# A change to a kernel

A Trainium2 kernel in raw Bass for eight cores. Each change is traced through the code before it is run; then its result is given, and at the end why.

## The inputs

From the reference program:

~~~python
kernel_name = 'mk_adj_preln_d4_adj_r2_31f38f'
~~~

The reference program's inputs, by name, type and shape, before any split over the cores:

~~~text
x: float32 [8, 1024, 64]
adj: float32 [1024, 1024]
L0_gnn_H: float32 [1024, 64]
L0_gnn_W: float32 [64, 64]
L0_gnn_W_ind: float32 [64, 64]
L0_gnn_a_node: float32 [64]
L0_gnn_a_gn: float32 [64]
L0_gnn_a_ge: float32 [64]
L0_gnn_fcW: float32 [64, 128]
L0_gnn_fcb: float32 [128]
L0_gnn_av: float32 [128]
L1_gnn_intervention_value: float32 [1, 64]
L1_gnn_W1: float32 [64, 128]
L1_gnn_b1: float32 [64]
L1_gnn_W2: float32 [64, 64]
L1_gnn_b2: float32 [64]
L2_gnn_Wh: float32 [8, 64, 128]
L2_gnn_bh: float32 [8, 128]
L2_gnn_W_out: float32 [1024, 64]
L2_gnn_b_out: float32 [64]
L3_gnn_W: float32 [64, 64]
~~~

## The kernel

This version passes the check below. Parts that the changes do not touch are left out, as marked.

~~~python
from contextlib import ExitStack
import numpy as np
import concourse.bass as bass
from concourse import mybir
B, N, F = 8, 1024, 64
E = 64
P = 128
T = N // P
TT = T // 2
HALF = N // 2
HEADS, HID = 8, 128
EPS = 1e-5
# ... lines 13 to 17 left out
ROWS = P // HEADS
GROUPS = N // ROWS
BLOCKS = GROUPS // 2
QUADS = 2
CAP = 64
COLS = QUADS * CAP
EACH = ROWS // TT
OCTS = BLOCKS // 8
# ... lines 26 to 36 left out
W1_COLS = dict(w1a=P, w1b=P, w2=P, w2t=P, w3t=P, b1=1, b2=1, b2_row=F, iv=F, b_out=F,
               wh_t=HEADS * P, wh=HEADS * HID, w_out=HEADS * F, bh=HEADS)
class Steps:
    def __init__(self, eng, sem):
        self.eng, self.sem, self.n = eng, sem, 0
    def did(self, ins):
        ins.then_inc(self.sem, 1)
        self.n += 1
    def wait(self):
        self.eng.wait_ge(self.sem, self.n)
# ... lines 47 to 55 left out
def half(par):
    return slice(par * F, (par + 1) * F)
def gnn_stack(nc, x, adj_t, adj_n, w0, w1, out):
    life = ExitStack()
    in_use = []
    def sb(name, shape, dt=fp32, scope=life):
        return scope.enter_context(nc.sbuf_tensor(name, shape, dt))
# ... lines 63 to 65 left out
    def sems(prefix, names):
        return {n: sem(f"{prefix}_{n}") for n in names.split()}
# ... lines 68 to 71 left out
    with life:
        ps = life.enter_context(nc.psum_tensor("ps", [P, 8, HALF], fp32))
        bank = [ps[:, i, :] for i in range(8)]
# ... lines 75 to 78 left out
        ident = sb("ident", [P, P])
        eps_col = sb("eps_col", [P, 1])
        one_col = sb("one_col", [P, 1])
        ones = sb("ones", [P, P])
# ... lines 83 to 87 left out
        adj16 = sb("adj16", [P, T, N], bf16)
        adjT = sb("adjT", [P, T, N])
        r2 = sb("r2", [P, T, F])
# ... lines 91 to 93 left out
        dinv = sb("dinv", [P, T])
        late = [adj16[:, i, :].bitcast(fp32) for i in range(T)]
        x3, hn3, z3, own3, res = (a.rearrange("p (t f) -> p t f", f=F) for a in late[:5])
        hT3, o3 = late[5:7]
        odd_n = sb("odd_n", [P, T])
# ... lines 99 to 104 stand in the diff
            return col[:, :].unsqueeze(2).to_broadcast([P, T, F])
        LN = "added stats var centred rooted inverse normal transposed ready"
        def ln_vector(eng, s, n=0, added=0, adds=(), between=None, to=xs, hn=hn, counted=0):
            for i, (tiles, rows, arrived) in enumerate(adds or [(slice(0, T), None, None)] * (n >= counted)):
                if arrived is not None:
                    eng.wait_ge(*arrived)
                if rows is not None:
                    nc.vector.tensor_tensor(to[:, tiles, :], xs[:, tiles, :], rows, ALU.add).then_inc(s["added"], 1)
                    eng.wait_ge(s["added"], added + i + 1)
                for t in range(tiles.start, tiles.stop):
                    nc.vector.bn_stats(ln_six[:, t, :], to[:, t, :]).then_inc(s["stats"], 1)
            if n >= counted:
                eng.wait_ge(s["stats"], (n + 1 - counted) * T)
# ... lines 118 to 134 left out
        def ln_scalar(eng, s, n=0):
# ... lines 136 to 149 left out
        def ln_tensor(eng, s, b, n=0, hn=hn):
# ... lines 151 to 155 left out
        def ln_transposed(eng, s, b, n=0, hT=hT):
            eng.wait_ge(s["transposed"], n + 1)
            nc.scalar.activation(hT[:, :], bank[b], ACT.Copy).then_inc(s["ready"], 1)
        def other_entries(eng, junk, q, done):
            if q >= 2:
                eng.wait_ge(done, q - 1)
            nc.vector.scalar_tensor_tensor(junk[:, q % 2, :], adjT[:, q, :], 0.0, adjT[:, q, :], ALU.not_equal,
                                           ALU.not_equal, accum_out=odd_n[:, q:q + 1]).then_inc(done, 1)
# ... lines 164 to 201 left out
        deg4, rdegT, indT, gT, mixT, cT, m1 = (sb(n, [P, HALF], scope=l0) for n in
# ... lines 203 to 208 left out
        CHUNK = 2
        x_in, w0a_in, w0_in, w1_in = (sem(n) for n in ("x_in", "w0a_in", "w0_in", "w1_in"))
        adj_in = [sem(f"adj_in{i}") for i in range(T // CHUNK)]
        k_ = sems("l0", "const zero zeroed ones own_v mask_t count mask_x ranks rank_out counted cnt_out slots_chosen weights "
                        "proj proj_s "
                        "s none_t none_n mask_n alpha_max top_p top_row top_n top_v alpha_exp alpha_t alpha_ts agg agg_out agg_exp g_f "
# ... lines 215 to 221 stand in the diff
        def slot_sums(part, par):
            b = bank[4] if par == 0 else bank[(3, 6)[part]]
# ... lines 224 to 227 left out
        def columns_of(tt):
            return slice(tt * P, (tt + 1) * P)
# ... lines 230 to 238 left out
        def more_tensor(eng):
            for i in range(E - SLOTS):
                eng.wait_ge(m_["chosen"], i + 1)
# ... lines 242 to 246 left out
                mm.then_inc(m_["gathered"], 1)
# ... lines 248 to 253 left out
        def more_vector(eng):
# ... lines 255 to 257 left out
            for i in range(E - SLOTS):
                k = SLOTS + i
                nc.vector.tensor_scalar(selx[:, :], rank[:, :], float(k + 1), None, ALU.is_equal)\
                    .then_inc(m_["chosen"], 1)
                eng.wait_ge(m_["gathered"], i + 1)
# ... lines 263 to 283 left out
                for par in range(2):
                    nc.vector.scalar_tensor_tensor(of_half(xz[:, :, :], par), of_half(xd[:, :, :], par), 1.0,
                                                   got_more(par)[:, :, 0:F], ALU.add, ALU.add).then_inc(m_["z"], 1)
# ... lines 287 to 294 left out
        with nc.Block() as block:
            @block.sync
            def _(eng):
# ... lines 298 to 300 left out
                for i in range(T // CHUNK):
                    s = slice(i * CHUNK, (i + 1) * CHUNK)
                    eng.dma_start(adjT[:, s, :], adj_t[:, s, :]).then_inc(adj_in[i], 16)
                eng.dma_start(w1_s[:, :], w1).then_inc(w1_in, 16)
# ... lines 305 to 307 left out
            def _(eng):
                nc.gpsimd.memset(ident[:, :], 0.0).then_inc(k_["zero"], 1)
                nc.gpsimd.memset(ones[:, :], 1.0).then_inc(k_["ones"], 1)
                nc.gpsimd.memset(eps_col[:, :], EPS).then_inc(k_["const"], 1)
                eng.wait_ge(k_["zero"], 1)
                eng.affine_select(out=ident[:, :], in_=ident[:, :], compare_op=ALU.not_equal, fill=1.0,
                                  base=0, pattern=[[-1, P]], channel_multiplier=1).then_inc(k_["const"], 1)
# ... lines 315 to 318 left out
                for mask in (tri, tri2, ones2):
                    nc.gpsimd.memset(mask[:, :], 1.0).then_inc(k_["zero"], 1)
                eng.wait_ge(k_["zero"], 4)
                for mask in (tri, tri2):
                    eng.affine_select(out=mask[:, :], in_=mask[:, :], compare_op=ALU.is_ge, fill=0.0,
                                      base=0, pattern=[[1, P]], channel_multiplier=-1).then_inc(k_["zeroed"], 1)
                eng.affine_select(out=ones2[:, 0:E], in_=ones2[:, 0:E], compare_op=ALU.is_ge, fill=0.0,
                                  base=E - 1, pattern=[[0, E]], channel_multiplier=-1).then_inc(k_["zeroed"], 1)
                eng.wait_ge(k_["zeroed"], 2)
                for mask in (tri2, ones2):
                    eng.affine_select(out=mask[:, E:P], in_=mask[:, E:P], compare_op=ALU.is_ge, fill=0.0,
                                      base=-E, pattern=[[0, E]], channel_multiplier=1).then_inc(k_["const"], 1)
# ... lines 331 to 340 left out
                nc.gpsimd.tensor_scalar(NN[:, :, :], NN[:, :, :], NEG_EDGE, None, ALU.add).then_inc(k_["none_n"], 1)
                eng.wait_ge(k_["beta"], 1)
                def blend(t):
                    eng.wait_ge(k_["diff"], t + 1)
                    nc.gpsimd.tensor_tensor(dd[:, t % RING, :, :], dd[:, t % RING, :, :],
                                            beta[:, t, :].unsqueeze(2).to_broadcast([P, SLOTS, F]), ALU.mult)\
                        .then_inc(k_["blended"], 1)
                def weigh(t):
                    eng.wait_ge(k_["wgt"], 1)
                    eng.wait_ge(k_["elu"], t + 1)
                    nc.gpsimd.tensor_tensor(ee[:, t, :, :], ee[:, t, :, :],
                                            wgt[:, t, :].unsqueeze(2).to_broadcast([P, SLOTS, F]), ALU.mult)\
# ... lines 353 to 361 stand in the diff
                    blend(t)
                    weigh(t - 2)
# ... lines 364 to 367 left out
            def _(eng):
                def unread(n):
                    for _ in range(n):
                        nc.tensor.matmul(bank[7][:, 0:P], ones[:, :], ones[:, :], start=True, stop=True)
                eng.wait_ge(k_["ones"], 1)
                unread(18)
                eng.wait_ge(k_["const"], FIRST_CONST)
                ln_tensor(eng, ln0, 4)
                unread(3)
# ... lines 377 to 379 left out
                eng.wait_ge(w0a_in, 16)
                for tt in range(TT):
# ... lines 382 to 387 stand in the diff
                eng.wait_ge(k_["mask_t"], 1)
                nc.tensor.matmul(bank[6], ones2[:, :], MT[:, :], start=True, stop=True).then_inc(k_["count"], 1)
# ... lines 390 to 394 left out
                for i, mask in enumerate((MT, MX)):
                    for tt in range(TT):
                        mm = nc.tensor.matmul(bank[4][:, i * T + 2 * tt:i * T + 2 * tt + 2], mask[:, columns_of(tt)],
                                              ones2[:, 0:P:E], start=True, stop=True)
                mm.then_inc(k_["counted"], 1)
                def degrees(i):
                    eng.wait_ge(adj_in[i], 16)
                    for a in range(CHUNK):
                        for par in range(2):
                            at = (2 * a + par) * 32
                            mm = nc.tensor.matmul(bank[5][at:at + 32, :], ones[:, 0:32],
                                                  adjT[:, CHUNK * i + a, par * HALF:(par + 1) * HALF],
                                                  start=i == 0, stop=i == T // CHUNK - 1)
                    if i == T // CHUNK - 1:
                        mm.then_inc(k_["deg"], 1)
                def neighbours(q):
                    if q % CHUNK == 0:
                        eng.wait_ge(adj_in[q // CHUNK], 16)
# ... lines 413 to 424 stand in the diff
                    tt, par = divmod(j, 2)
                    for d in range(2):
# ... lines 427 to 437 stand in the diff
                            for par in range(2):
                                mm = nc.tensor.matmul(slot_sums(part, par)[:, tt, k, :], sel[half(par), k, columns_of(tt)],
                                                      G[half(par), :, F + part], start=True, stop=True)
                    return mm
                def gathered(t):
                    tt, par = divmod(t, 2)
                    if t >= 2:
                        eng.wait_ge(k_["z"], t - 1)
                    for k in range(SLOTS):
                        dst = bank[2 * par + k // 5][:, k % 5 * F:(k % 5 + 1) * F]
                        for j in range(3):
                            mm = nc.tensor.matmul(dst, sel[half(par), k, columns_of(tt)], G[half(par), j, 0:F],
                                                  start=j == 0, stop=j == 2)
                    mm.then_inc(k_["gathered"], 1)
# ... lines 452 to 456 left out
                nc.tensor.transpose(bank[6][0:F, 0:P], he[:, :], ident[:, :]).then_inc(k_["heT_p"], 1)
# ... lines 458 to 463 left out
                gathered(1)
                need = more_flag(eng)
                eng.wait_ge(k_["tanh"], 1)
                nc.tensor.matmul(bank[6][:, 2 * P:2 * P + E], c["av"], th_e[:, 0:E], start=True, stop=True)
# ... lines 468 to 488 stand in the diff
                    mm = nc.tensor.matmul(bank[5][half(par), columns_of(tt)], rdeg[:, j:j + 1].to_broadcast([P, F]),
# ... lines 490 to 496 stand in the diff
                        eng.wait_ge(k_["gT"], tt - 1)
                    eng.wait_ge(k_["weighed"], 2 * tt + 2)
                    b = bank[(6, 5)[tt % 2]]
                    for k in range(SLOTS + 1):
                        for par in range(2):
                            t = 2 * tt + par
                            rows = ee[:, t, k, :] if k < SLOTS else extra[:, t, :]
                            mm = nc.tensor.matmul(b[half(par), 0:P], rows, ident[:, :], start=k == 0, stop=k == SLOTS)
# ... lines 505 to 509 left out
                eng.wait_ge(k_["ind_out"], 1)
                for par in range(2):
                    nc.tensor.matmul(bank[(4, 7)[par]], c["fc"][:, par * P:(par + 1) * P], indT[:, :],
                                     start=True, stop=True).then_inc(k_["ind_pre"], 1)
# ... lines 514 to 516 left out
                def before_mix(tt):
                    eng.wait_ge(k_["gT"], tt + 1)
                    if tt >= 1:
                        eng.wait_ge(k_["tanh_g"], tt)
                    for par in range(2):
                        mm = nc.tensor.matmul(bank[7][:, columns_of(par)], c["fc"][:, par * P:(par + 1) * P],
                                              gT[:, columns_of(tt)], start=True, stop=True)
                    mm.then_inc(k_["pre"], 1)
                def difference(tt):
                    eng.wait_ge(k_["tanh_g"], tt + 1)
                    if tt >= 1:
                        eng.wait_ge(k_["dif_tanh"], tt)
                    for par in range(2):
                        mm = nc.tensor.matmul(bank[4][half(par), columns_of(tt)], c["av"][:, 0:F], th_g[:, par, :],
                                              start=False, stop=True, skip_group_check=True)
# ... lines 532 to 538 stand in the diff
                for par in range(2):
                    nc.tensor.matmul(bank[4][half(par), :], nav[:, :], th_i[:, par, :], start=True, stop=False,
                                     skip_group_check=True)
                before_mix(1)
# ... lines 543 to 557 stand in the diff
                eng.wait_ge(k_["const"], FIRST_CONST)
                ln_scalar(eng, ln0)
                nc.scalar.preload_act_table(ACT.Exp)
# ... lines 561 to 573 left out
                eng.wait_ge(k_["top_v"], 1)
# ... lines 575 to 581 left out
                nc.scalar.activation(heT[:, :], bank[6][0:F, 0:P], ACT.Copy).then_inc(k_["heT_v"], 1)
# ... lines 583 to 587 left out
                def slot_exp(t):
                    eng.wait_ge(k_["z"], t + 1)
                    nc.scalar.activation(ee[:, t, :, :], zz[:, t % RING, :, :], ACT.Exp, bias=neg_one[:, :])\
# ... lines 591 to 602 stand in the diff
                if_more(eng, need, more_scalar)
                eng.wait_ge(k_["rdeg_p"], 1)
                nc.scalar.activation(rdegT[:, :], bank[5], ACT.Copy).then_inc(k_["rdeg_s"], 1)
                slot_exp(3)
                slot_exp(4)
                def group_out(tt):
                    eng.wait_ge(k_["summed"], tt + 1)
                    nc.scalar.activation(gT[:, columns_of(tt)], bank[(6, 5)[tt % 2]][:, 0:P], ACT.Identity,
                                         bias=neg_one[:, :]).then_inc(k_["gT"], 1)
                def group_tanh(tt):
                    eng.wait_ge(k_["pre"], tt + 1)
                    if tt >= 1:
                        eng.wait_ge(k_["dif"], tt)
                    nc.scalar.activation(th_g[:, :, :].rearrange("p a n -> p (a n)"), bank[7][:, 0:2 * P], ACT.Tanh,
                                         bias=c["fcb"]).then_inc(k_["tanh_g"], 1)
                def share(tt):
                    eng.wait_ge(k_["dif"], tt + 1)
                    nc.scalar.activation(cT[:, columns_of(tt)], bank[4][:, columns_of(tt)], ACT.Tanh, scale=0.5)\
                        .then_inc(k_["dif_tanh"], 1)
                group_out(0)
                for par in range(2):
                    eng.wait_ge(k_["ind_pre"], par + 1)
                    nc.scalar.activation(th_i[:, par, :], bank[(4, 7)[par]], ACT.Tanh, bias=c["fcb"])\
                        .then_inc(k_["ind_tanh"], 1)
# ... lines 627 to 642 left out
            def _(eng):
# ... lines 644 to 670 left out
                nc.vector.tensor_reduce(mrow[0:1, :, :], bank[5][0:1, 0:P].rearrange("p (a e) -> p e a", a=2).unsqueeze(1)
                                        .to_broadcast([1, 2, E, 2]), X, ALU.max).then_inc(k_["top_row"], 1)
# ... lines 673 to 676 left out
                nc.vector.tensor_copy(namax[:, :], bank[5][:, P:P + 1]).then_inc(k_["top_v"], 1)
                eng.wait_ge(k_["mask_x"], 1)
                eng.wait_ge(k_["ranks"], 1)
                nc.vector.tensor_tensor(rank[:, :], bank[7], MX[:, :], ALU.mult).then_inc(k_["rank_out"], 1)
                eng.wait_ge(k_["rank_out"], 1)
# ... lines 682 to 735 left out
                def diff(t):
                    eng.wait_ge(k_["gathered"], t + 1)
                    if t >= RING:
                        eng.wait_ge(k_["z"], t - RING + 1)
                    nc.vector.tensor_tensor(
                        by_bank(dd, t % RING), hW[:, t, 0:F].unsqueeze(1).unsqueeze(1).to_broadcast([P, 2, 5, F]),
                        slots_of(t), ALU.subtract).then_inc(k_["diff"], 1)
                def shifted(t):
                    eng.wait_ge(k_["blended"], t + 1)
                    if t >= RING:
                        eng.wait_ge(k_["elu"], t - RING + 1)
                    nc.vector.scalar_tensor_tensor(by_bank(zz, t % RING), by_bank(dd, t % RING), 1.0, slots_of(t),
                                                   ALU.add, ALU.add).then_inc(k_["z"], 1)
                def linear(t):
                    eng.wait_ge(k_["elu_exp"], t + 1)
# ... lines 751 to 759 stand in the diff
                eng.wait_ge(k_["none_n"], 1)
                eng.wait_ge(k_["se"], 1)
                nc.vector.tensor_tensor(sc[:, :, :], NN[:, :, :],
                                        bank[6][:, 2 * P:2 * P + E].unsqueeze(1).to_broadcast([P, T, E]),
                                        ALU.min).then_inc(k_["scored"], 1)
                st.did(nc.vector.tensor_copy(aggx[:, F + 1:F + 2], bank[6][:, 3 * P:3 * P + 1]))
                shifted(0)
# ... lines 767 to 792 left out
                def apart(tt):
                    cols = columns_of(tt)
                    eng.wait_ge(k_["gT"], tt + 1)
                    st.did(nc.vector.tensor_tensor(m1[:, cols], indT[:, cols], gT[:, cols], ALU.subtract))
                def group_mix(tt):
                    cols = columns_of(tt)
                    eng.wait_ge(k_["dif_tanh"], tt + 1)
                    st.wait()
                    st.did(nc.vector.scalar_tensor_tensor(m1[:, cols], cT[:, cols], -1.0, m1[:, cols], ALU.add, ALU.mult))
                    st.wait()
                    nc.vector.scalar_tensor_tensor(mixT[:, cols], m1[:, cols], -0.5, gT[:, cols], ALU.mult, ALU.add)\
                        .then_inc(k_["mixed"], 1)
# ... lines 805 to 811 stand in the diff
                def degree_inverse():
                    eng.wait_ge(k_["deg_t"], 1)
                    got = bank[5].rearrange("p (t j a r) -> p t j a r", t=TT, j=2, a=2)[:, :, :, :, 0]
                    to = deg[:, :].rearrange("p (t a) -> p t a", a=2)
                    st.did(nc.vector.tensor_copy(to, got[:, :, 0, :]))
                    st.wait()
                    st.did(nc.vector.tensor_tensor(to, to, got[:, :, 1, :], ALU.add))
                    st.wait()
                    st.did(nc.vector.tensor_scalar(rdeg[:, :], deg[:, :], 1.0, None, ALU.max))
                    st.wait()
# ... lines 822 to 831 stand in the diff
                eng.wait_ge(k_["ind"], 1)
                eng.wait_ge(k_["rdeg_s"], 1)
                nc.vector.tensor_tensor(indT[:, :], bank[7], rdegT[:, :], ALU.mult).then_inc(k_["ind_out"], 1)
                linear(3)
                shifted(5)
                diff(6)
                linear(4)
                diff(7)
                shifted(6)
                linear(5)
                shifted(7)
                eng.wait_ge(k_["ind_out"], 1)
# ... lines 844 to 857 left out
                eng.wait_ge(k_["stats"], T)
        l0.close()
        retire_semaphores()
        l2 = ExitStack()
        OT = sb("OT", [P, HEADS, HALF], scope=l2)
        adjM = sb("adjM", [P, T, N], bf16, scope=l2)
        Sel = sb("Sel", [P, T * 2 * OCTS, CAP, 8], bf16, scope=l2)
        rep = sb("rep", [P, T, HEADS, ROWS], bf16, scope=l2)
        pos = sb("pos", [P, T * GROUPS], bf16, scope=l2)
        gsum = sb("gsum", [P, 1], scope=l2)
# ... lines 868 to 874 stand in the diff
        gsq = OT[:, 0, :]
        anyf = OT[:, 1, :].rearrange("p (q g) -> p q g", q=T)
# ... lines 877 to 900 stand in the diff
                    for tt in (2 * a, 2 * a + 1):
                        mm = nc.tensor.matmul(rows_in[a][:, tt % 2 * P:(tt % 2 + 1) * P], src[:, tt * P:(tt + 1) * P],
                                              weight, start=True, stop=True)
                    mm.then_inc(v_["vnat"], 1)
                def neighbour_sum(qs, a):
                    for q in qs:
                        for par in range(2):
                            at = par * HALF + a * HALF // 2
                            mm = nc.tensor.matmul(hid_in[a][half(par), :], hn[:, q, :], adjT[:, q, at:at + HALF // 2],
                                                  start=False, stop=q == T - 1, skip_group_check=True)
                    return mm
                for step in range(MAX_STEPS):
# ... lines 913 to 915 left out
                    else:
                        eng.wait_ge(v_["w12_out"], 3)
                        src, w_own, w_sum = hidT, w12[:, 0:P], w12[:, P:2 * P]
                    for a in range(2):
                        if step > 0:
                            eng.wait_ge(v_["hid_out"], 2 * (step - 1) + a + 1)
                        in_rows(src, w_sum, a)
                        nc.tensor.matmul(hid_in[a], w_own, src[:, a * HALF // 2:(a + 1) * HALF // 2],
                                         start=True, stop=False, skip_group_check=True)
# ... lines 925 to 930 stand in the diff
                                             start=quad == 0, stop=False, skip_group_check=True)
                            for back in range(1, TT):
                                mm = nc.tensor.matmul(bank[3][:, (q0 + back) * GROUPS:q1 * GROUPS], ones16[:, :],
                                                      anyb[:, q0:q1 - back, :], start=False, stop=quad == QUADS - 1 and back == TT - 1,
                                                      skip_group_check=True)
                        mm.then_inc(v_["pos"], 1)
                    for part in range(2):
                        eng.wait_ge(v_["v"], 2 * step + part + 1)
                        for a in range(2):
                            mm = neighbour_sum(range(part * TT, (part + 1) * TT), a)
                            if part == 1:
                                mm.then_inc(v_["hid"], 1)
                for a in range(2):
                    eng.wait_ge(v_["hid_out"], 2 * (MAX_STEPS - 1) + a + 1)
                    in_rows(hidT, w["w2t"], a)
            @block.scalar
# ... lines 947 to 961 stand in the diff
                    for q in range(3 * step, min(3 * step + 3, T)):
                        for par in range(2):
                            rows = adjT[:, q, par * HALF:(par + 1) * HALF]
                            nc.scalar.activation(adjM[:, q, par * HALF:(par + 1) * HALF]
                                                 .rearrange("p (b t r) -> p b t r", t=TT, b=BLOCKS),
                                                 rows.rearrange("p (t b r) -> p b t r", t=TT, b=BLOCKS), ACT.Identity,
                                                 bias=far_col[:, :], scale=FAR).then_inc(v_["mask"], 1)
                    eng.wait_ge(v_["w12_out"], 3)
                    for a in range(2):
                        eng.wait_ge(v_["hid"], 2 * step + a + 1)
                        nc.scalar.activation(hidT[:, a * HALF // 2:(a + 1) * HALF // 2], hid_in[a], ACT.Relu,
                                             bias=(b12 if step else w["b1"])[:, :]).then_inc(v_["hid_out"], 1)
            @block.gpsimd
            def _(eng):
                nc.gpsimd.memset(far_col[:, :], -FAR).then_inc(v_["far"], 1)
                nc.gpsimd.memset(ones16[:, :], 1.0).then_inc(v_["far"], 1)
                nc.gpsimd.memset(Gbd[:, :, :], 0.0).then_inc(v_["zero"], 1)
# ... lines 979 to 995 stand in the diff
                                            ALU.max, apply_absolute_value=True).then_inc(v_["any_"], 1)
                def v_out(step):
                    for a in range(2):
                        eng.wait_ge(v_["vnat"], 2 * step + a + 1)
                        got = rows_in[a].rearrange("p (t f) -> p t f", f=F)
                        to = hn[:, a * TT:(a + 1) * TT, :]
                        if step == 0:
                            nc.vector.tensor_copy(to, got).then_inc(v_["v"], 1)
                        else:
                            eng.wait_ge(v_["w12_out"], 3)
                            nc.vector.tensor_tensor(to, got, b12_row[:, :].unsqueeze(1).to_broadcast([P, TT, F]),
                                                    ALU.add).then_inc(v_["v"], 1)
# ... lines 1008 to 1010 left out
                eng.wait_ge(v_["any_"], T)
                nc.vector.tensor_scalar(anyb[:, :, :], anyf[:, :, :], 0.0, None, ALU.is_gt).then_inc(v_["anyb"], 1)
                v_out(1)
                eng.wait_ge(v_["anyb"], 1)
                eng.wait_ge(v_["pos"], 1)
                nc.vector.tensor_tensor(pos[:, :], bank[3], anyb[:, :, :].rearrange("p q g -> p (q g)"), ALU.mult)\
                    .then_inc(v_["posm"], 1)
                eng.wait_ge(v_["posm"], 1)
                FIRST = 36
                def choose(ks):
                    for k in ks:
                        nc.vector.tensor_scalar(Sel[:, :, k, :], pos[:, :].rearrange("p (o b) -> p o b", b=8),
                                                float(k + 1), None, ALU.is_equal)\
                            .then_inc(v_["chosen"], 1)
# ... lines 1025 to 1027 left out
                nc.vector.tensor_tensor(xs[:, :, :], xs[:, :, :], w["b2_row"].unsqueeze(1).to_broadcast([P, T, F]),
                                        ALU.add).then_inc(v_["base"], 1)
                eng.wait_ge(v_["base"], 1)
        far = sb("far", [P, 2 * OCTS, QUADS, CAP, 2], bf16, scope=l2)
        p1, p2, p3 = (sb(n, [P, T, F], bf16, scope=l2) for n in ("p1", "p2", "p3"))
        xr = zT[:, :].rearrange("p (t f) -> p t f", f=F)
        Y = sb("Y", [P, BLOCKS, HEADS, TT, EACH], scope=l2)
# ... lines 1035 to 1042 left out
        q_ = sems("heads", "split1 rest split2 split3 y y_s y_v gathered xc_s xc_v far_p far_s far_v vt vt_s vt_v "
                           "scores top weights inverse normal turned turned_out values ot_s ot_v own odd_n")
        with ExitStack():
            @block.tensor
            def _(eng):
# ... lines 1048 to 1062 left out
                eng.wait_ge(v_["mask"], 2 * T)
                eng.wait_ge(v_["chosen"], CAP)
                for blk in range(OCTS):
                    distances(blk)
                eng.wait_ge(v_["dinv"], 1)
# ... lines 1068 to 1071 left out
                mm.then_inc(v_["dinv_p"], 1)
                ln_tensor(eng, ln, 6, 1)
                eng.wait_ge(ln["ready"], 2)
                eng.wait_ge(v_["g_out"], 2)
                for h in range(HEADS):
                    if h >= 4:
                        eng.wait_ge(q_["y_s"] if h % 2 == 0 else q_["y_v"], (h - 4) // 2 + 1)
                    if h == 1:
                        eng.wait_ge(v_["dinv_s"], 1)
# ... lines 1081 to 1086 left out
                def gathered(u):
                    o, quad = divmod(u, QUADS)
                    if u < 4:
                        eng.wait_ge(q_["far_s"] if u % 2 == 0 else q_["far_v"], u // 2 + 1)
                    elif u == 4:
                        eng.wait_ge(q_["y_s"], HEADS // 2)
                        eng.wait_ge(q_["y_v"], HEADS // 2)
                    for i in range(TT):
                        q = quad * TT + i
                        for j, part in enumerate((p1, p2, p3)):
                            for par in range(2):
                                g0 = (q * 2 + par) * OCTS + o
                                mm = nc.tensor.matmul(bank[u][half(par), :], part[:, q, :], Sel[:, g0, :, :],
                                                      start=i == 0 and j == 0, stop=i == TT - 1 and j == 2)
                    mm.then_inc(q_["gathered"], 1)
# ... lines 1102 to 1184 left out
            def _(eng):
# ... lines 1186 to 1246 left out
            def _(eng):
# ... lines 1248 to 1329 left out
        zf, z_nat, oT = taken(Y[:, :, :, :, :].rearrange("p b h t r -> p (b h t r)"), N, T * F, HALF)
        z_nat = z_nat.rearrange("p (t f) -> p t f", f=F)
# ... lines 1332 to 1335 left out
        h_ = sems("out", "own cat biased leaky joined z z_out zf z_nat z_natv scores masked own_top top weights turned "
                         "turned_s turned_v values oT back r2 worst bad flags inverse scaled adj")
# ... lines 1338 to 1356 left out
        def last_vector(eng, s, n, between=None):
# ... lines 1358 to 1366 left out
            nc.vector.tensor_tensor(own3[:, :, :], own3[:, :, :], x3[:, :, :], ALU.add).then_inc(s["base"], 1)
# ... lines 1368 to 1370 left out
            eng.wait_ge(v_["dinv_s"], 1)
            nc.vector.tensor_tensor(o3[:, :], bank[3], dinvT[:, :], ALU.mult).then_inc(s["scaled"], 1)
            eng.wait_ge(s["base"], 1)
            eng.wait_ge(s["back"], 1)
            nc.vector.tensor_tensor(late[4], late[3], bank[4], ALU.add).then_inc(s["sum"], 1)
# ... lines 1376 to 1383 left out
        with ExitStack():
            @block.sync
            def _(eng):
# ... lines 1387 to 1394 left out
            def _(eng):
# ... lines 1396 to 1417 left out
                transpose_back(bank[6], zT).then_inc(h_["z_nat"], 1)
# ... lines 1419 to 1436 left out
                def values(i, js):
                    eng.wait_ge(h_["turned_s"], 4 * i + 4)
                    eng.wait_ge(h_["turned_v"], 4 * i + 4)
                    eng.wait_ge(h_["z_natv"], 1)
# ... lines 1441 to 1458 left out
                nc.tensor.matmul(bank[0][0:1, 0:4], ones[:, 0:1], bad[:, :], start=True, stop=True)\
                    .then_inc(h_["bad"], 1)
# ... lines 1461 to 1466 stand in the diff
            def _(eng):
                for i in range(ITEMS):
# ... lines 1469 to 1475 left out
                nc.scalar.activation(zT[:, :], bank[7], ACT.Copy).then_inc(h_["z_out"], 1)
                for par in range(2):
                    nc.scalar.activation(zf[half(par), HALF:N], bank[7][half(1), :], ACT.Copy).then_inc(h_["zf"], 1)
                def weights(t):
# ... lines 1480 to 1482 left out
                    nc.scalar.activation(Po[:, t % 2, :], U[:, t % 2, :], ACT.Exp, bias=ntop[:, t:t + 1],
                                         accum_out=sum_o[:, t:t + 1]).then_inc(h_["weights"], 1)
                def turned(t):
                    eng.wait_ge(h_["turned"], t + 1)
                    nc.scalar.activation(PTo[:, t % 2, 0:4, t // 2, :], bank[4].rearrange("p (j n) -> p j n", j=4),
                                         ACT.Copy).then_inc(h_["turned_s"], 1)
# ... lines 1489 to 1496 left out
                nc.scalar.activation(oT, bank[7], ACT.Copy).then_inc(h_["oT"], 1)
# ... lines 1498 to 1500 left out
            def _(eng):
# ... lines 1502 to 1508 left out
                                                   ALU.mult, ALU.max).then_inc(h_["leaky"], 1)
                eng.wait_ge(h_["z_out"], 1)
# ... lines 1511 to 1517 stand in the diff
                        eng.wait_ge(h_["weights"], t - 1)
                    b = 2 * (t % 2)
                    nc.vector.memset(tick[:, :], 0.0).then_inc(h_["own_top"], 1)
                    eng.wait_ge(h_["own_top"], t + 1)
                    nc.vector.tensor_tensor_reduce(U[:, t % 2, :], ps[:, b:b + 2, :].rearrange("p a n -> p (a n)"),
                                                   adj16[:, t, :], 1.0, -3.0e38, ALU.mult, ALU.max,
# ... lines 1524 to 1531 left out
                eng.wait_ge(adj16_in, 16)
# ... lines 1533 to 1551 left out
                st.did(nc.vector.tensor_scalar(badrow[:, :], badrow[:, :], 1.0, None, ALU.min))
                st.wait()
                nc.vector.tensor_copy(flags[0:1, 1:2], badrow[:, :]).then_inc(h_["flags"], 1)
# ... lines 1555 to 1563 stand in the diff
                eng.wait_ge(h_["r2"], 1)
                def asked():
# ... lines 1566 to 1568 left out
        l2.close()
# ... lines 1570 to 1579 left out
        g_ = sems("any", "own adj hT y y_out scores shifted weights normal turned turned_out sum sum_out cat biased "
                         "leaky z z_out back zg back2 r2")
        d_ = sems("l4", L3)
        with ExitStack():
# ... lines 1584 to 1602 left out
            def attend_scalar(eng, i, dst):
                eng.wait_ge(g_["shifted"], i + 1)
# ... lines 1605 to 1611 left out
                nc.scalar.activation(dst, bank[4][0:F, 0:P], ACT.Copy).then_inc(g_["sum_out"], 1)
            def attend_vector(eng, st, i, t):
# ... lines 1614 to 1621 left out
                nc.vector.tensor_reduce(topg[:, :], Ug[:, :], X, ALU.max, negate=True).then_inc(g_["shifted"], 1)
# ... lines 1623 to 1627 left out
            def any_sync(eng):
                eng.wait_ge(h_["r2"], 1)
                eng.dma_start(adjF[:, :, :], adj_n).then_inc(g_["adj"], 16)
                eng.wait_ge(g_["adj"], 16)
                last_sync(eng, d_)
            def any_tensor(eng):
# ... lines 1634 to 1659 left out
                mm.then_inc(g_["back"], 1)
# ... lines 1661 to 1746 left out
        tt = min((k for k in range(TT) if used[g, k] < EACH), key=lambda k: (tile_load[a, k], k))
# ... lines 1748 to 1769 left out
def kernel(x, adj, L0_gnn_H, L0_gnn_W, L0_gnn_W_ind, L0_gnn_a_node, L0_gnn_a_gn, L0_gnn_a_ge, L0_gnn_fcW, L0_gnn_fcb,
# ... lines 1771 to 1782 left out
        np.repeat(np.asarray(L0_gnn_av).reshape(P, 1), P, axis=1), np.asarray(L0_gnn_fcb).reshape(P, 1)], 1)
    W1, W2, Wh, Wo = (np.asarray(a) for a in (L1_gnn_W1, L1_gnn_W2, L2_gnn_Wh, L2_gnn_W_out))
    wh_t = twice(np.transpose(Wh, (2, 0, 1)), axis=2).reshape(P, HEADS * P)
# ... lines 1786 to 1798 left out
~~~

## The check

Each version is built for the chip and then run in the instruction-level simulator with its race detector on. The run must end, and the outputs must be finite and agree with the reference within bounds. A version can fail by a data race, a semaphore race, a deadlock, NaN or inf, wrong values, a read of memory that it has not written, or a refusal by the build. The simulator fills memory that was never written with NaN and refuses most reads of bytes that still belong to an earlier tile.

## Change 1, to the kernel above

~~~diff
--- before.py
+++ after.py
@@ -99,6 +99,7 @@
         deg = sb("deg", [P, T])
         adj16_in = nc.alloc_semaphore(name="adj16_in")
         bad = sb("bad", [P, 4])
+        b2_rep = sb("b2_rep", [P, P])
         def flat(a):
             return a[:, :, :].rearrange("p t f -> p (t f)")
         def per_feature(col):
@@ -215,7 +216,7 @@
                         "he heT_p heT_v edge_z tanh se g_s small_g small_gv small_gexp beta sums_e small_s small_sv small_sexp "
                         "wgt scored cmax cmax_t flags "
                         "gathered diff blended z elu_exp elu weighed summed deg deg_out deg_t deg_n rdeg_p rdeg_s "
-                        "ind ind_out ind_pre ind_tanh gT pre tanh_g dif dif_tanh mixed back added stats")
+                        "b2 ind ind_out ind_pre ind_tanh gT pre tanh_g dif dif_tanh mixed back added stats")
         m_ = sems("more", "own chosen gathered small exp_small z exp_z done")
         ln0 = sems("ln0", LN)
         tile_order = [2 * tt + par for par in range(2) for tt in range(TT)]
@@ -353,9 +354,6 @@
                         .then_inc(k_["weighed"], 1)
                 for t in range(4):
                     blend(t)
-                for a in adj_in:
-                    eng.wait_ge(a, 16)
-                eng.dma_start(adj16[:, :, :], adj_n).then_inc(adj16_in, 16)
                 weigh(0)
                 weigh(1)
                 for t in range(4, T):
@@ -382,6 +380,7 @@
                     mm = nc.tensor.matmul(bank[tt][:, 0:258], hT[:, columns_of(tt)], c["proj"], start=True, stop=True)
                     if tt % 2 == 1:
                         mm.then_inc(k_["proj"], 1)
+                unread(4)
                 eng.wait_ge(k_["alpha_max"], 1)
                 nc.tensor.transpose(bank[5][0:1, 0:P], amax[:, :], ident[:, :]).then_inc(k_["top_p"], 1)
                 eng.wait_ge(k_["const"], CONSTS)
@@ -413,12 +412,13 @@
                     mm = adjacency_product(bank[7], hWi, q)
                     if q == T - 1:
                         mm.then_inc(k_["ind"], 1)
+                eng.wait_ge(k_["rank_out"], 1)
+                unread(2)
                 eng.wait_ge(k_["alpha_exp"], 1)
                 for tt in range(TT):
                     mm = nc.tensor.transpose(bank[6][:, columns_of(tt)], LG[:, columns_of(tt)], ident[:, :])
                 mm.then_inc(k_["alpha_t"], 1)
-                eng.wait_ge(k_["top_v"], 1)
-                degrees(0)
+                unread(2)
                 eng.wait_ge(k_["proj_s"], 6)
                 eng.wait_ge(k_["alpha_ts"], 1)
                 for j in range(T):
@@ -427,11 +427,11 @@
                         mm = nc.tensor.matmul(bank[0][half(d), 0:F + 1], alT[:, tt, half(par)], hW[:, j, :],
                                               start=j == 0, stop=j == T - 1)
                 mm.then_inc(k_["agg"], 1)
-                degrees(1)
-                eng.wait_ge(k_["rank_out"], 1)
-                neighbours(0)
                 eng.wait_ge(k_["cmax"], 1)
                 nc.tensor.transpose(bank[2][0:1, 0:P], cmax[:, :], ident[:, :]).then_inc(k_["cmax_t"], 1)
+                neighbours(0)
+                eng.wait_ge(k_["top_v"], 1)
+                degrees(0)
                 def slot_scores(part):
                     for tt in range(TT):
                         for k in range(SLOTS):
@@ -468,21 +468,23 @@
                 nc.tensor.matmul(bank[6][:, 3 * P:3 * P + 1], th_e[:, :], c["av"][:, 0:1], start=True, stop=True)\
                     .then_inc(k_["se"], 1)
                 neighbours(1)
-                degrees(2)
-                degrees(3)
+                degrees(1)
                 neighbours(2)
                 gathered(2)
                 eng.wait_ge(k_["scored"], 1)
                 eng.wait_ge(k_["g_s"], 2)
                 slot_scores(1).then_inc(k_["small_s"], 1)
+                degrees(2)
+                gathered(3)
+                degrees(3)
                 neighbours(3)
-                gathered(3)
-                neighbours(4)
+                gathered(4)
                 eng.wait_ge(k_["deg_out"], 1)
                 transpose_back(bank[5], deg4).then_inc(k_["deg_t"], 1)
-                gathered(4)
+                neighbours(4)
                 neighbours(5)
                 if_more(eng, need, more_tensor)
+                gathered(5)
                 eng.wait_ge(k_["deg_n"], 1)
                 for j in range(T):
                     tt, par = divmod(j, 2)
@@ -490,7 +492,6 @@
                                           ident[:, :], start=True, stop=True)
                 mm.then_inc(k_["rdeg_p"], 1)
                 neighbours(6)
-                gathered(5)
                 neighbours(7)
                 def summed(tt):
                     if tt >= 2:
@@ -532,7 +533,9 @@
                     mm.then_inc(k_["dif"], 1)
                 def back(tt):
                     eng.wait_ge(k_["mixed"], tt + 1)
-                    nc.tensor.transpose(bank[tt][:, 0:P], mixT[:, columns_of(tt)], ident[:, :])\
+                    if tt >= 2:
+                        eng.wait_ge(k_["added"], tt - 1)
+                    nc.tensor.transpose(bank[tt % 2][:, 0:P], mixT[:, columns_of(tt)], ident[:, :])\
                         .then_inc(k_["back"], 1)
                 eng.wait_ge(k_["ind_tanh"], 2)
                 before_mix(0)
@@ -543,15 +546,29 @@
                 difference(0)
                 summed(2)
                 difference(1)
-                back(0)
                 before_mix(2)
                 summed(3)
+                back(0)
                 difference(2)
                 back(1)
                 before_mix(3)
+                wt = w["wh_t"].rearrange("d (h a) -> d h a", h=HEADS)
+                def squared(hs):
+                    for h in hs:
+                        nc.tensor.matmul(bank[3][:, h * F:(h + 1) * F], wt[:, h, :], wt[:, h, 0:F],
+                                         start=True, stop=True)
+                eng.wait_ge(w1_in, 16)
+                eng.wait_ge(k_["z"], T)
+                squared(range(0, 4))
                 difference(3)
                 back(2)
+                eng.wait_ge(k_["b2"], 1)
+                nc.tensor.matmul(bank[6][:, 0:P], w["w2"], w["w1a"], start=True, stop=True)
+                nc.tensor.matmul(bank[6][:, P:2 * P], w["w2"], w["w1b"], start=True, stop=True)
+                nc.tensor.matmul(bank[6][:, 2 * P:2 * P + 1], w["w1a"], w["b2"], start=True, stop=True)
+                nc.tensor.matmul(bank[6][:, 3 * P:4 * P], b2_rep[:, :], w["w1b"], start=True, stop=True)
                 back(3)
+                squared(range(4, HEADS))
             @block.scalar
             def _(eng):
                 nc.scalar.preload_act_table(ACT.Sqrt)
@@ -591,12 +608,12 @@
                         .then_inc(k_["elu_exp"], 1)
                 slot_exp(0)
                 slot_exp(1)
-                eng.wait_ge(k_["deg"], 1)
-                nc.scalar.activation(deg4[:, :], bank[5], ACT.Copy).then_inc(k_["deg_out"], 1)
                 eng.wait_ge(k_["scored"], 2)
                 for t in range(T):
                     nc.scalar.activation(sc[:, t, :], sc[:, t, :], ACT.Exp, bias=nmx[:, t:t + 1],
                                          accum_out=zacc[:, t:t + 1]).then_inc(k_["sums_e"], 1)
+                eng.wait_ge(k_["deg"], 1)
+                nc.scalar.activation(deg4[:, :], bank[5], ACT.Copy).then_inc(k_["deg_out"], 1)
                 eng.wait_ge(k_["small_sv"], 3)
                 nc.scalar.activation(ex2[:, 1, :, :], ex2[:, 1, :, :], ACT.Exp).then_inc(k_["small_sexp"], 1)
                 slot_exp(2)
@@ -751,9 +768,9 @@
                     eng.wait_ge(k_["z"], t + 1)
                     nc.vector.scalar_tensor_tensor(ee[:, t, :, :], ee[:, t, :, :], 1.0,
                                                    zz[:, t % RING, :, :], ALU.min, ALU.max).then_inc(k_["elu"], 1)
-                diff(0)
                 eng.wait_ge(k_["small_gexp"], 1)
                 st.did(nc.vector.tensor_scalar(beta[:, :, :], ex2[:, 0, :, :], 1.0, None, ALU.add))
+                diff(0)
                 st.wait()
                 nc.vector.reciprocal(beta[:, :, :], beta[:, :, :]).then_inc(k_["beta"], 1)
                 diff(1)
@@ -805,7 +822,7 @@
                 def group_add(tt):
                     eng.wait_ge(k_["back"], tt + 1)
                     to = xs[:, 2 * tt:2 * tt + 2, :].rearrange("p a f -> p (a f)")
-                    nc.vector.tensor_tensor(to, to, bank[tt][:, 0:P], ALU.add).then_inc(k_["added"], 1)
+                    nc.vector.tensor_tensor(to, to, bank[tt % 2][:, 0:P], ALU.add).then_inc(k_["added"], 1)
                     eng.wait_ge(k_["added"], tt + 1)
                     for t in (2 * tt, 2 * tt + 1):
                         nc.vector.bn_stats(ln_six[:, t, :], xs[:, t, :]).then_inc(k_["stats"], 1)
@@ -822,10 +839,12 @@
                     nc.vector.reciprocal(rdeg[:, :], rdeg[:, :]).then_inc(k_["deg_n"], 1)
                 linear(1)
                 diff(4)
+                shifted(3)
                 degree_inverse()
-                shifted(3)
                 if_more(eng, need, more_vector)
                 nc.vector.memset(more[:, :], 0.0).then_inc(m_["done"], 1)
+                eng.wait_ge(w1_in, 16)
+                nc.vector.tensor_scalar(b2_rep[:, :], ones[:, :], w["b2"], None, ALU.mult).then_inc(k_["b2"], 1)
                 linear(2)
                 diff(5)
                 shifted(4)
@@ -868,7 +887,6 @@
         hidT = sb("hidT", [P, HALF], scope=l2)
         w12 = sb("w12", [P, 2 * P], scope=l2)
         b12, b12_row = sb("b12", [P, 1], scope=l2), sb("b12_row", [P, F], scope=l2)
-        b2_rep = sb("b2_rep", [P, P], scope=l2)
         anyb = sb("anyb", [P, T, GROUPS], bf16, scope=l2)
         far_col = sb("far_col", [P, 1], scope=l2)
         ones16 = sb("ones16", [P, P], bf16, scope=l2)
@@ -877,24 +895,15 @@
         odd = OT[:, 2:4, :].rearrange("p a n -> p (a n)").bitcast(bf16).rearrange("p (a n) -> p a n", a=2)
         ln = sems("ln", LN)
         hid_in, rows_in = ([bank[i][:, 0:HALF // 2] for i in pair] for pair in ((1, 0), (2, 4)))
-        v_ = sems("l1", "iv b2 hid hid_out vnat v w12 b12 w12_out any_ anyb pos posm "
-                        "mask far chosen rep zero g g_sq g_out base root dinv dinv_p dinv_s")
+        v_ = sems("l1", "iv hid hid_out vnat v b12 w12_out any_ anyb pos posm "
+                        "mask far chosen rep zero g_sq g_out base root dinv dinv_p dinv_s")
         program = ExitStack()
         block = program.enter_context(nc.Block())
         with ExitStack():
             @block.tensor
             def _(eng):
-                eng.wait_ge(v_["b2"], 1)
-                nc.tensor.matmul(bank[5][:, 0:P], w["w2"], w["w1a"], start=True, stop=True)
-                nc.tensor.matmul(bank[5][:, P:2 * P], w["w2"], w["w1b"], start=True, stop=True)
-                nc.tensor.matmul(bank[6][:, 0:1], w["w1a"], w["b2"], start=True, stop=True)
-                nc.tensor.matmul(bank[6][:, P:2 * P], b2_rep[:, :], w["w1b"], start=True, stop=True)\
-                    .then_inc(v_["w12"], 1)
-                wt = w["wh_t"].rearrange("d (h a) -> d h a", h=HEADS)
-                for h in range(HEADS):
-                    mm = nc.tensor.matmul(bank[7][:, h * F:(h + 1) * F], wt[:, h, :], wt[:, h, 0:F],
-                                          start=True, stop=True)
-                mm.then_inc(v_["g"], 1)
+                for _ in range(13):
+                    nc.tensor.matmul(bank[7][:, 0:P], ident[:, :], ones[:, :], start=True, stop=True)
                 eng.wait_ge(v_["iv"], 1)
                 transpose_pairs(bank[4], hn).then_inc(ln["transposed"], 1)
                 def in_rows(src, weight, a):
@@ -925,6 +934,7 @@
                     if step == 1:
                         eng.wait_ge(v_["anyb"], 1)
                         eng.wait_ge(v_["far"], 2)
+                        eng.wait_ge(v_["g_out"], 2)
                         for quad in range(QUADS):
                             q0, q1 = quad * TT, (quad + 1) * TT
                             nc.tensor.matmul(bank[3][:, q0 * GROUPS:q1 * GROUPS], tri[:, :], anyb[:, q0:q1, :],
@@ -947,15 +957,13 @@
             def _(eng):
                 ln_scalar(eng, ln)
                 nc.scalar.activation(dinv[:, :], deg[:, :], ACT.Sqrt, bias=one_col[:, :]).then_inc(v_["root"], 1)
-                eng.wait_ge(v_["w12"], 1)
-                nc.scalar.activation(w12[:, :], bank[5][:, 0:2 * P], ACT.Copy).then_inc(v_["w12_out"], 1)
+                nc.scalar.activation(w12[:, :], bank[6][:, 0:2 * P], ACT.Copy).then_inc(v_["w12_out"], 1)
                 ln_transposed(eng, ln, 4)
-                eng.wait_ge(v_["g"], 1)
-                nc.scalar.activation(gsq, bank[7], ACT.Square, accum_out=gsum[:, :]).then_inc(v_["g_sq"], 1)
+                nc.scalar.activation(gsq, bank[3], ACT.Square, accum_out=gsum[:, :]).then_inc(v_["g_sq"], 1)
                 eng.wait_ge(v_["zero"], 1)
                 for par in range(2):
                     nc.scalar.activation(Gbd[half(par), :, half(par)],
-                                         bank[7][half(par), :].rearrange("f (h a) -> f h a", h=HEADS), ACT.Copy)\
+                                         bank[3][half(par), :].rearrange("f (h a) -> f h a", h=HEADS), ACT.Copy)\
                         .then_inc(v_["g_out"], 1)
                 eng.wait_ge(v_["far"], 2)
                 for step in range(MAX_STEPS):
@@ -979,17 +987,16 @@
                 for g in range(T):
                     nc.gpsimd.tensor_copy(rep[:, g, :, :], ident[:, g * ROWS:(g + 1) * ROWS].unsqueeze(1)
                                           .to_broadcast([P, HEADS, ROWS])).then_inc(v_["rep"], 1)
+                eng.dma_start(adj16[:, :, :], adj_n).then_inc(adj16_in, 16)
             @block.vector
             def _(eng):
-                nc.vector.tensor_scalar(b2_rep[:, :], ones[:, :], w["b2"], None, ALU.mult).then_inc(v_["b2"], 1)
                 ln_vector(eng, ln, counted=1)
                 eng.wait_ge(v_["root"], 1)
                 nc.vector.reciprocal(dinv[:, :], dinv[:, :]).then_inc(v_["dinv"], 1)
                 eng.wait_ge(ln["normal"], 2)
                 nc.vector.tensor_copy(hn[0:1, 0, :], w["iv"][0:1, :]).then_inc(v_["iv"], 1)
-                eng.wait_ge(v_["w12"], 1)
-                nc.vector.tensor_tensor(b12[:, :], bank[6][:, 0:1], w["b1"], ALU.add).then_inc(v_["w12_out"], 1)
-                nc.vector.tensor_copy(b12_row[:, :], bank[6][:, P:P + F]).then_inc(v_["w12_out"], 1)
+                nc.vector.tensor_tensor(b12[:, :], bank[6][:, 2 * P:2 * P + 1], w["b1"], ALU.add).then_inc(v_["w12_out"], 1)
+                nc.vector.tensor_copy(b12_row[:, :], bank[6][:, 3 * P:3 * P + F]).then_inc(v_["w12_out"], 1)
                 def neighbours(q):
                     cols = adjT[:, q, :].rearrange("p (a t b r) -> p a b t r", a=2, t=TT, b=BLOCKS)
                     nc.vector.tensor_reduce(anyf[:, q, :].rearrange("p (a b) -> p a b", a=2), cols, XY,
@@ -1461,6 +1468,8 @@
                 eng.wait_ge(h_["oT"], 1)
                 transpose_back(bank[6], oT).then_inc(h_["back"], 1)
                 need["tensor"] = flag(eng)
+                for _ in range(24):
+                    nc.tensor.matmul(bank[7][:, 0:P], ident[:, :], ones[:, :], start=True, stop=True)
                 eng.wait_ge(h_["adj"], 16 * (T // CHUNK))
                 last_tensor(eng, c_, 2)
             @block.scalar
@@ -1511,7 +1520,9 @@
                 for par in range(2):
                     nc.vector.tensor_copy(zf[half(par), 0:HALF], zT[half(0), :]).then_inc(h_["zf"], 1)
                 eng.wait_ge(h_["z_nat"], 1)
-                nc.vector.tensor_copy(z_nat, bank[6].rearrange("p (t f) -> p t f", f=F)).then_inc(h_["z_natv"], 1)
+                nc.vector.tensor_tensor(z_nat, bank[6].rearrange("p (t f) -> p t f", f=F),
+                                        w["b_out"].unsqueeze(1).to_broadcast([P, T, F]), ALU.add)\
+                    .then_inc(h_["z_natv"], 1)
                 def masked(t):
                     eng.wait_ge(h_["scores"], t + 1)
                     if t >= 2:
@@ -1555,9 +1566,6 @@
                 eng.wait_ge(h_["back"], 1)
                 st.did(nc.vector.tensor_tensor(r2[:, :, :], bank[6].rearrange("p (t f) -> p t f", f=F),
                                                per_feature(sum_o), ALU.mult))
-                st.wait()
-                st.did(nc.vector.tensor_tensor(r2[:, :, :], r2[:, :, :],
-                                               w["b_out"].unsqueeze(1).to_broadcast([P, T, F]), ALU.add))
                 st.wait()
                 nc.vector.scalar_tensor_tensor(r2[:, :, :], r2[:, :, :], 0.01, r2[:, :, :], ALU.mult, ALU.max)\
                     .then_inc(h_["r2"], 1)
~~~

### Trace

1. The hunks in order.
 - `b2_rep` moves from scope `l2` to `life`, and `k_` gains `b2`.
 - The `adj16` DMA and its `adj_in` waits leave gpsimd in the first block.
 - `unread(4)` and two `unread(2)` write bank 7. `rank_out` is awaited earlier.
 - `degrees`, `neighbours` and `gathered` are reordered (banks 5, 7 and 0–3).
 - `back` uses `bank[tt % 2]` with a wait on `added`.
 - `squared` fills bank 3, and four products fill bank 6.
 - Scalar takes `deg4` after the `sums_e` loop. Vector swaps `diff(0)` with the beta add, moves `shifted(3)` up and writes `b2_rep`.
 - In the second block, `b2`, `w12` and `g` leave `v_`, 13 fillers enter, bank 3 waits for `g_out`, and readers move to banks 6 and 3. The DMA arrives on gpsimd.
 - In the last part there are 24 fillers on bank 7, and `b_out` is added into `z_nat`.

2. Space: `b2_rep` is [P, P] fp32, 512 bytes per partition. It only changes scope, so the second phase keeps its size and the first grows by 512 bytes.

3. Do the fillers destroy live data in bank 7? `unread(4)` precedes the ranks. The first `unread(2)` follows `eng.wait_ge(k_["rank_out"], 1)`, which vector raises with its read of bank 7. The second precedes `neighbours(0)`, the first product accumulated there. Matmuls complete in program order, so these writes have landed before the accumulation. The live sum begins after the last filler.

4. Can the earlier wait on `rank_out` block? Vector raises it after `top_v`, `mask_x` and `ranks`. The printed vector lines there wait for no `alpha_t` or `agg`. Tensor has already issued the count product and stands past the ranks code. No printed cycle.

5. Bank 5: `degrees(0)` still follows `top_v`. The four calls run 0, 1, 2, 3, with `start` at i=0 and `stop` at i=3. Calls between them use other banks or `slot_scores(1)`, which uses banks 4 and 6. The degree sum is intact.

6. Does the later `deg4` copy make a cycle? Scalar awaits `deg` before `small_sexp`. `degrees(3)` now follows `gathered(3)`, which needs `z` ≥ 2. Scalar's own `slot_exp(1)` already needed `z` ≥ 2, so `shifted(1)` cannot depend on the later `small_sexp`. `slot_scores(1)` needs `scored` ≥ 1, raised before `shifted(0)`. The chain closes without a cycle.

7. `gathered(4)` needs `z` ≥ 3 and precedes `deg_t`. `gathered(5)` needs `z` ≥ 4, hence `shifted(3)`. Vector runs `diff(4)` and `shifted(3)` before `degree_inverse`. `blend(3)` comes before `weigh(0)` on gpsimd, so `blended` reaches 4 without `wgt`. The extra-slot branch on vector still comes after `shifted(3)`, and on tensor still before `gathered(5)`. Its bank choices are left out, but `z` ≥ 4 and that relative order are kept.

8. `back`: for tt=0 and 1 the banks are 0 and 1, after `mixed`, which vector raises after `shifted(7)`. For tt=2, `added` ≥ 1 means vector has read bank 0; tt=3 needs `added` ≥ 2 for bank 1. Could vector be stuck before `group_add(0)`? Even if it mixes all four first, `group_mix(3)` needs `difference(3)`, issued before `back(2)`. No cycle. `group_add` reads the same `tt % 2`.

9. Bank 3: `squared` waits for `z` ≥ 8, so the final slot read is over, and for `w1_in` ≥ 16, so the weights have arrived. Bank 6: `summed(2)` was read by `group_out(2)`, and `before_mix(2)` waited for `gT` ≥ 3. `k_["b2"]` covers `b2_rep`, whose writer waited for `w1_in`; its `ones` were ordered by earlier tensor results. Columns 0–256 and 384–511 fit in 512, each a separate overwrite.

10. Are these products complete for the second block? Bank 6's come before `back(3)`, which vector awaits through `group_add(3)` and `stats`; the block boundary follows. The last half of `squared` has no increment, but scalar reads bank 3 only after `ln_transposed`, whose transpose is later on the in-order tensor engine. Tensor overwrites bank 3 for `pos` only after `g_out` ≥ 2, beyond the `g_sq` read. `w12_out` still gets one scalar and two vector increments.

11. Do scalar and vector meet in bank 6? Scalar reads `bank[6][:, 0:2 * P]` into `w12`; vector reads column 256 and columns 384–447. Vector awaits `root` and `normal`, neither raised by the `w12` copy, so nothing printed orders the two reads. Before, scalar used bank 5. The Trainium skill's PSUM page counts even two engines' simultaneous reads of one bank and quadrant as a collision. The bytes are disjoint and neither access writes, so no value depends on the order. Whether the check reports such a pair is not settled by the code, and this remains open.

12. `adj16`: the DMA is now issued in the second block, and vector's out part still has `eng.wait_ge(adj16_in, 16)`. The semaphore is allocated outside the retired sets. The `late` views belong to the later path.

13. `b_out`: the output was (weights · z) / sum + b. It is now (weights · (z + b)) / sum, and the same weights give `sum_o`, so the result agrees up to rounding. One PSUM input and one SBUF input are legal on vector. The 24 fillers follow the `oT` wait, which covers scalar's read of bank 7.

14. Forecast: semaphore counts, data lifetimes and algebra all close. The riskiest new access is the pair of reads in bank 6. Tensor's writes to it are closed by `back(3)`, but the overlap between the two readers is only read against read. A pass is somewhat likelier, with a bank conflict as the alternative.

Verdict before the run: it passes the check (chance of passing: 60 in 100).

### Result

The version failed with a data race.

~~~text
PsumBankConflict: PSUM bank conflict (core 0): DVE READ(ps) and the earlier Activation READ(ps) both use PSUM bank 6, partitions 0-31, and nothing orders them: the earlier instruction is Activation instruction #51 and engine DVE is only synchronized with Activation instructions through #50.
Prior Instruction I-4797 : ACT Activation out=[dt.float32@w12_set:[[256, 128], [1, 256]]] in=[dt.float32@ps_set+3072:[[4096, 128], [1, 256]], 0, 1, 0] func=ActivationFunctionType.Copy  update:S[l1_w12_out]++1
Current Instruction I-4872 : DVE TensorTensor out=[dt.float32@b12_set:[[1, 128], [1, 1]]] in=[dt.float32@ps_set+3328:[[4096, 128], [1, 1]], dt.float32@w1_s_set+640:[[3402, 128], [1, 1]]] op=AluOpType.add  update:S[l1_w12_out]++1
~~~

## Trying a fix

Step 11 found this pair and left it open: ACT instruction #51 copies bank 6 into `w12`, while vector's `b12` read is synchronized only through #50, the `root` activation. Vector must wait for that copy's `w12_out` increment, which also covers `b12_row`.

~~~diff
--- before.py
+++ after.py
@@ -996,4 +996,5 @@
                 eng.wait_ge(ln["normal"], 2)
                 nc.vector.tensor_copy(hn[0:1, 0, :], w["iv"][0:1, :]).then_inc(v_["iv"], 1)
+                eng.wait_ge(v_["w12_out"], 1)
                 nc.vector.tensor_tensor(b12[:, :], bank[6][:, 2 * P:2 * P + 1], w["b1"], ALU.add).then_inc(v_["w12_out"], 1)
                 nc.vector.tensor_copy(b12_row[:, :], bank[6][:, 3 * P:3 * P + F]).then_inc(v_["w12_out"], 1)
~~~

Only scalar can have raised `w12_out` when vector waits for 1; vector's own two increments follow in its queue, so the total stays 3 and no semaphore race arises. Scalar's copy needs nothing that vector does after `iv`, so no cycle forms. Both vector reads of bank 6 then follow the copy. The remaining risk is a second conflict hidden in the reordered first block or in left-out lines. Chance of passing: 85 in 100.

The patched version passed the check.

The pass confirms that the missing order between the two bank 6 readers was the only fault the check met; the patched version was not run on a chip. The one wait cures the fault. It gives up the overlap of scalar's `w12` copy with vector's two reads, and keeps the whole change. Putting the `b12` and `b12_row` products in another bank might keep that overlap, but no run tested it.

## Why change 1 failed

The deciding rule is that two engines may not be in one PSUM bank and quadrant at once, even read against read and at disjoint columns. It comes from the check's message, and the Trainium skill's PSUM page agrees. Before the change scalar read bank 5 and vector bank 6, so separate banks protected these lines with no wait between them.

A chip would be exposed too: that page measured such overlaps as error 1004 with mostly wrong read data. Whether these two reads meet in time on a chip is not run.

The trace in hindsight. Step 11 found the exact pair and the missing order, then left it open: "neither access writes, so no value depends on the order", and "Whether the check reports such a pair is not settled by the code". It had just cited the PSUM page, which counts ScalarE-read with VectorE-read as a collision and measured wrong data from it, so on a chip the values can be wrong when the two reads overlap, and while both stay in bank 6, on the same quadrants, only an order between them rules that out. The check's list of faults names a data race but not a bank conflict, so only the result shows that such a pair is reported as one. Even so, an unordered pair that the page counts as a collision, under a check with a race detector, should have made failure the forecast.

Step 14 then wrote "only read against read" and ranked a pass above a fault that no printed wait closes. Step 11's other remark, that `root` and `normal` are "neither raised by the `w12` copy", was right and should have decided the forecast. Step 10 counted three increments on `w12_out`, but a correct total does not order the two readers. The patched version keeps that total and adds only the wait.

To carry over. When a change packs results with readers on two engines into one PSUM bank and quadrant, find a wait that orders those readers against each other, even where both only read and their columns are disjoint.
